# A change to a kernel

A Trainium2 kernel in raw Bass. Each change is traced through the code before it is run; then its result is given, and at the end why.

## The inputs

From the reference program:

~~~python
kernel_name = 'mk_perceiver_d1_seqx_r8_88a35f'
~~~

The reference program's inputs, by name, type and shape:

~~~text
x: float32 [16, 64, 256]
ctx_2048: float32 [16, 128, 256]
itok_BxS_0_1023: int32 [16, 64]
L0_xattn_W_kvc: float32 [256, 64]
L0_xattn_W_dq: float32 [256, 96]
L0_xattn_W_uq: float32 [96, 2048]
L0_xattn_W_qr: float32 [96, 1024]
L0_xattn_W_uk: float32 [64, 2048]
L0_xattn_W_kr: float32 [64, 64]
L0_xattn_W_uv: float32 [64, 2048]
L0_xattn_W_o: float32 [2048, 256]
L0_attn_W_qkv: float32 [768, 256]
L0_attn_b_qkv: float32 [768]
L0_attn_W_out: float32 [256, 256]
L0_attn_b_out: float32 [256]
L0_ffn_router_w: float32 [256, 64]
L0_ffn_router_bias: float32 [64]
L0_ffn_wg: float32 [64, 256, 64]
L0_ffn_wu: float32 [64, 256, 64]
L0_ffn_wd: float32 [64, 64, 256]
L0_ffn_swg: float32 [2, 256, 256]
L0_ffn_swu: float32 [2, 256, 256]
L0_ffn_swd: float32 [2, 256, 256]
~~~

## The kernel

This version passes the check below. Parts that the changes do not touch are left out, as marked.

~~~python
from contextlib import ExitStack
import concourse.bass as bass
from concourse import mybir
ALU = mybir.AluOpType
ACT = mybir.ActivationFunctionType
F32 = mybir.dt.float32
BF16 = mybir.dt.bfloat16
I32 = mybir.dt.int32
U32 = mybir.dt.uint32
AX = mybir.AxisListType
P = 128
NB, LQ, D = 16, 64, 256
LK = 128
N = NB * LQ
NT = N // P
BT = P // LQ
DC = D // P
H, HD = 16, 128
KVC, QC, R = 64, 96, 64
# ... lines 20 to 27 left out
E, F, TOPK = 64, 64, 4
NSH, HS = 2, 256
CAP = P
SLOTS = N * TOPK
NBLK = (SLOTS + E * (CAP - 1)) // CAP
QB = 4
QBUF = 4
NQ = -(-NBLK // (QB * QBUF)) * QBUF
# ... lines 36 to 53 stand in the diff
    with stack:
        def sb(name, shape, dt=F32):
            return stack.enter_context(nc.sbuf_tensor(name, shape, dt))
        def sem(name):
            return stack.enter_context(nc.semaphore(name))
        x_sb = sb("x_sb", [P, NT, D])
# ... lines 60 to 79 left out
        big = sb("big", [P, 8192 + H * HD])
# ... lines 81 to 84 left out
        ident = sb("ident", [P, P])
        ones_f = sb("ones_f", [P, P])
# ... lines 87 to 96 left out
        e_iota = sb("e_iota", [P, E])
        half_neg = sb("half_neg", [P, 1])
        stats = sb("stats", [P, 3, 6])
        held = sb("held", [P, 1])
        mv = sb("mv", [P, 3, 2])
        rstd = sb("rstd", [P, 3, 2])
        rn = sb("rn", [P, D])
# ... lines 104 to 118 left out
        held_p = sb("held_p", [P, NT])
# ... lines 120 to 132 left out
        logit = sb("logit", [P, NT, E])
        biased = sb("biased", [P, E])
# ... lines 135 to 141 stand in the diff
        row_s = sb("row_s", [P, 3, NT])
        silu = sb("silu", [P, 2, 512])
        hid = sb("hid", [P, 2, 512])
        hidT = sb("hidT", [P, 2, 512])
        GW = 512 * DC
        shared = big[:, 0:3 * GW]
# ... lines 148 to 159 stand in the diff
        spare = uqk_flat
# ... lines 161 to 167 stand in the diff
                 ON[:, :, :, :].rearrange("p a b c -> p (a b c)")]
# ... lines 169 to 175 stand in the diff
        def bank(b):
# ... lines 177 to 184 stand in the diff
        got = [sem(f"got{k}") for k in range(GB)]
        ld_x, ld_ctx, ld_w1, ld_w2, ld_small, ld_late, st_out = (sem(n) for n in (
            "ld_x", "ld_ctx", "ld_w1", "ld_w2", "ld_small", "ld_late", "st_out"))
        zeroed, consts, masks, mask_step = (sem(n) for n in ("zeroed", "consts", "masks", "mask_step"))
        su_pe, su_ev = sem("su_pe"), sem("su_ev")
        names = """x_stat x_aggr x_veps x_rstd x_norm x_nT_pe x_nT x_ctxT_pe x_ctxT x_kvT_pe x_kvT
            x_qcT_pe x_qcT x_kr_pe x_krb x_kr x_kvn_pe x_kvn x_q_pe x_q x_qr_pe x_sin0 x_sin1 x_qn0 x_qn1 x_qt_pe0 x_qt_pe1 x_qt_pe2 x_qt_pe3 x_qt0 x_qt1 x_qt2 x_qt3
            x_s0_pe x_s1_pe x_mx0 x_mx1 x_sub0 x_sub1 x_exp0 x_exp1
            x_pl0_pe x_ph0_pe x_pl1_pe x_ph1_pe x_pl0 x_ph0 x_pl1 x_ph1
            x_o0_pe x_o1_pe x_rec0 x_rec1 x_on0 x_on1 x_ot0_pe x_ot1_pe x_ot0 x_ot1 x_y_pe x_res
# ... lines 195 to 201 stand in the diff
        def done(eng, name, t):
            if isinstance(t, int) and t < 0:
                return
            eng.wait_ge(S[name], t + 1)
        ZEROS = NBLK * CAP * D // P // ZW
# ... lines 207 to 221 left out
        SETUP = 8
        block = stack.enter_context(nc.Block())
# ... lines 224 to 230 stand in the diff
                    steps[(kind, what)](tiles[kind])
        def run_tiles(eng, steps):
            interleave(steps, 0, None, None)
            interleave(steps, 1, 0, None)
            with eng.Fori(2, NT) as t:
                interleave(steps, t, t - 1, t - 2)
            interleave(steps, None, NT - 1, NT - 2)
            interleave(steps, None, None, NT - 1)
        def halves(buf):
            return buf[:, 0:GW], buf[:, GW:2 * GW], buf[:, 2 * GW:3 * GW].rearrange("p (n d) -> p n d", d=D)
        def run_quads(eng, step):
# ... lines 242 to 246 left out
            for g in range(NQ - QBUF, NQ):
                step(g, g % QBUF, g // QBUF)
        def shared_hidden(eng, ops, u):
            k = u % 2
# ... lines 251 to 261 stand in the diff
            sp.dma_start(ctx_sb[:, :, :], ctxr[0]).then_inc(ld_ctx, 16)
            sp.dma_start(st_uqT, w_uqT).then_inc(ld_w1, 16)
            sp.dma_start(st_kuvT[:, 0, :, :], w_ukuvT[:, 0, :, :]).then_inc(ld_w1, 16)
            sp.dma_start(w_qr_sb[:, :], w_qr).then_inc(ld_w1, 16)
            sp.dma_start(st_kuvT[:, 1, :, :], w_ukuvT[:, 1, :, :]).then_inc(ld_late, 16)
            sp.dma_start(w_o_sb, w_o.rearrange("(h p) d -> p h d", p=HD)).then_inc(ld_late, 16)
            sp.dma_start(w_qkvT[:, :, :], w_qkv_T).then_inc(ld_late, 16)
            sp.dma_start(w_outT[:, :, :], w_out_T).then_inc(ld_late, 16)
            sp.dma_start(bqk_sb[:, :], b_qk).then_inc(ld_late, 16)
            sp.dma_start(bv_sb[:, :], b_v.rearrange("(o d) -> o d", o=1).to_broadcast([P, D])).then_inc(ld_late, 16)
            sp.dma_start(bout_sb[:, :], b_out.rearrange("(o d) -> o d", o=1).to_broadcast([P, D])).then_inc(ld_late, 16)
# ... lines 273 to 291 stand in the diff
                    done(sp, "q_xT_pe", g - QBUF)
                sp.dma_start(x_blk[k].rearrange("p (j d) -> p j d", j=QB),
                             xs.rearrange("(g j p) d -> g p j d", j=QB, p=P)[g]).then_inc(ld_tok[k], 16)
# ... lines 295 to 316 left out
        def _(pool):
# ... lines 318 to 322 left out
            g.memset(half_neg[:, :], -0.5).then_inc(zeroed, 1)
            g.memset(kv_nat[:, :, KVC:KVC + 1], 1.0).then_inc(consts, 1)
            g.memset(v_nat[:, :, 2 * SD:2 * SD + 1], 1.0).then_inc(consts, 1)
            g.iota(key_iota[:, :], pattern=[[1, LK]], base=0, channel_multiplier=0,
                   allow_small_or_imprecise_dtypes=True).then_inc(consts, 1)
# ... lines 328 to 336 stand in the diff
                            base=0, pattern=[[-1, P]], channel_multiplier=1).then_inc(consts, 1)
            for b in range(BT):
                g.affine_select(out=pick[:, b, :, :], in_=pick[:, b, :, :], compare_op=ALU.not_equal,
                                fill=1.0, base=-LQ * b, pattern=[[0, 2], [-1, LQ]],
                                channel_multiplier=1).then_inc(consts, 1)
            g.affine_select(out=causal[:, :, :], in_=causal[:, :, :], compare_op=ALU.is_ge,
                            fill=NEG, base=0, pattern=[[-LQ, BT], [-1, LQ]],
                            channel_multiplier=1).then_inc(consts, 1)
            g.affine_select(out=head_of[:, :], in_=ones_f[:, 0:P // SD], compare_op=ALU.is_ge,
                            fill=0.0, base=0, pattern=[[-SD, P // SD]],
                            channel_multiplier=1).then_inc(mask_step, 1)
            pool.wait_ge(mask_step, 1)
            g.affine_select(out=head_of[:, :], in_=head_of[:, :], compare_op=ALU.is_ge,
                            fill=0.0, base=SD - 1, pattern=[[SD, P // SD]],
                            channel_multiplier=-1).then_inc(consts, 1)
            def x_rstd(t):
                done(pool, "x_veps", t)
                g.tensor_tensor(rstd[:, 0, 1:2], rstd[:, 0, 0:1], half_neg[:, :], ALU.pow).then_inc(S["x_rstd"], 1)
            def x_qn(t):
# ... lines 356 to 358 left out
            def a_rstd(t):
                done(pool, "a_veps", t)
                g.tensor_tensor(rstd[:, 1, 1:2], rstd[:, 1, 0:1], half_neg[:, :], ALU.pow).then_inc(S["a_rstd"], 1)
            def a_qbd(t):
# ... lines 363 to 371 left out
            def a_resb(t):
# ... lines 373 to 375 left out
                if isinstance(t, int) and t == 0:
                    pool.wait_ge(ld_late, 16 * LATE)
                g.tensor_tensor(x_sb[:, t, :], x_sb[:, t, :], bout_sb[:, :], ALU.add).then_inc(S["a_resb"], 1)
# ... lines 379 to 399 stand in the diff
                               y_blk[k].rearrange("p (j d) -> p j d", j=QB)).then_inc(st_y[k], 16)
            run_quads(pool, store_quad)
            for k in range(QBUF):
                pool.wait_ge(st_y[k], 16 * (NQ // QBUF))
            for n in range(TOPK * NT):
                t, j = divmod(n, TOPK)
# ... lines 406 to 412 stand in the diff
            def turned_key_weights():
                dve.wait_ge(ld_w2, 48)
                v.tensor_scalar(w_kr_rot[:, 0:HALF], w_kr_sb[:, HALF:R], -1.0, None, ALU.mult).then_inc(masks, 1)
# ... lines 416 to 422 stand in the diff
                dist2 = rt_b[:, :, :].rearrange("p h r -> p (h r)").rearrange("p (t k) -> p t k", t=NT)
                v.tensor_tensor(dist, key_iota[:, :].unsqueeze(1).to_broadcast([P, NT, LK]),
                                seg_f[:, :].unsqueeze(2).to_broadcast([P, NT, LK]), ALU.subtract).then_inc(masks, 1)
                dve.wait_ge(masks, 4)
                v.tensor_scalar(dist2, dist, 0.0, NEG, ALU.is_gt, ALU.mult).then_inc(masks, 1)
                v.tensor_scalar(dist, dist, float(-LOOKBACK), NEG, ALU.is_lt, ALU.mult).then_inc(masks, 1)
# ... lines 429 to 431 left out
            def keep(n, formed):
                _, dst, src = formed
                dve.wait_ge(su_pe, n + 1)
                v.tensor_copy(dst, src).then_inc(su_ev, 1)
            def s_uvo(g):
# ... lines 437 to 464 left out
                v.tensor_copy(xnT[:, :, :], bank(1)[:, 0:DC * P].rearrange("p (c n) -> p c n", c=DC)).then_inc(S["x_nT"], 1)
# ... lines 466 to 468 left out
                v.tensor_copy(qcT[:, :], bank(3)[0:QC, 0:P]).then_inc(S["x_qcT"], 1)
# ... lines 470 to 511 left out
            def x_on(t, b):
                banks = ((1, 4), (3, 0))[b]
                done(dve, f"x_o{b}_pe", t)
                for n, k in enumerate(banks):
                    o = bank(k)[:, 0:4 * (KVC + 1)].rearrange("p (h c) -> p h c", h=4)
                    v.reciprocal(x_rec[:, b, 4 * n:4 * n + 4], o[:, :, KVC]).then_inc(S[f"x_rec{b}"], 1)
                dve.wait_ge(S[f"x_rec{b}"], 2 * t + 2)
                done(dve, f"x_ot{b}_pe", t - 1)
                for n, k in enumerate(banks):
                    o = bank(k)[:, 0:4 * (KVC + 1)].rearrange("p (h c) -> p h c", h=4)
                    last = v.tensor_tensor(ON[:, b, 4 * n:4 * n + 4, :], o[:, :, 0:KVC],
                                           x_rec[:, b, 4 * n:4 * n + 4].unsqueeze(2).to_broadcast([P, 4, KVC]), ALU.mult)
                last.then_inc(S[f"x_on{b}"], 1)
# ... lines 525 to 527 left out
                v.tensor_tensor(x_sb[:, t, :], x_sb[:, t, :], bank(4)[:, 0:D], ALU.add).then_inc(S["x_res"], 1)
# ... lines 529 to 535 left out
                v.tensor_copy(anT[:, :, :], bank(5)[:, 0:DC * P].rearrange("p (c n) -> p c n", c=DC)).then_inc(S["a_nT"], 1)
# ... lines 537 to 564 left out
            def a_res(t):
                done(dve, "a_y_pe", t)
                done(dve, "a_resb", t)
                v.tensor_tensor(x_sb[:, t, :], x_sb[:, t, :], bank(6)[:, 0:D], ALU.add).then_inc(S["a_res"], 1)
            def r_norm(t):
                def step(n, ins):
                    ins.then_inc(S["r_pick"], 1)
                    dve.wait_ge(S["r_pick"], PICKS * t + n)
                done(dve, "a_res", t)
                v.memset(held[:, :], 0.0)
                step(1, v.bn_stats(stats[:, 2, :], x_sb[:, t, :]))
                v.memset(held[:, :], 0.0)
                step(2, v.bn_aggr(mv[:, 2, :], stats[:, 2, :]))
# ... lines 578 to 584 stand in the diff
                def step(n, ins):
                    ins.then_inc(S["r_pick"], 1)
                    dve.wait_ge(S["r_pick"], PICKS * t + n)
                done(dve, "r_l_pe", t)
                if isinstance(t, int) and t == 0:
                    dve.wait_ge(ld_r, 32)
                    dve.wait_ge(su_ev, SETUP)
                logits_t = bank(7)[:, D:D + E]
                v.tensor_copy(logit[:, t, :], logits_t).then_inc(S["r_pick"], 1)
                step(6, v.tensor_tensor(biased[:, :], logits_t, rb_sb[:, :], ALU.add))
                v.memset(held[:, :], 0.0)
                step(7, v.max(top_v[:, :], biased[:, :]))
                v.memset(held[:, :], 0.0)
                step(8, v.max_index(top_i[:, :], top_v[:, :], biased[:, :]))
# ... lines 599 to 606 stand in the diff
                ("x", 6): x_kr, ("a", 3): a_v, ("x", 8): x_rope, ("a", 4.5): a_soft,
# ... lines 608 to 614 stand in the diff
                ins.then_inc(route, 1)
# ... lines 616 to 673 stand in the diff
                done(dve, "q_hT_pe", g - 1)
                up = bank(2).rearrange("p (j w f) -> p j w f", j=QB, w=2)[:, :, 1, :]
                v.tensor_tensor(hid_q, sil_q.unsqueeze(2).to_broadcast([P, QB, 2, F]),
                                up.unsqueeze(2).to_broadcast([P, QB, 2, F]), ALU.mult).then_inc(S["q_hid"], 1)
# ... lines 678 to 697 left out
        def _(act):
# ... lines 699 to 706 left out
            def x_ctxT(t):
                done(act, "x_ctxT_pe", t)
                done(act, "x_kvT_pe", t - 1)
                s.copy(ctxT[:, :, :, :], bank(0).rearrange("p (c b k) -> p c b k", c=DC, b=BT)).then_inc(S["x_ctxT"], 1)
            def x_kvT(t):
                done(act, "x_kvT_pe", t)
                done(act, "x_s1_pe", t - 1)
                s.copy(KK[0:KVC, :, :], bank(2)[0:KVC, 0:BT * LK].rearrange("p (b k) -> p b k", b=BT)).then_inc(S["x_kvT"], 1)
            def x_kvn(t):
# ... lines 716 to 722 stand in the diff
                done(act, "x_qt_pe3", t - 1)
                s.copy(QN[:, :, 0:KVC], ps[:, 2:4, :].rearrange("p a (h c) -> p (a h) c", c=KVC)).then_inc(S["x_q"], 1)
            def x_qt(t):
# ... lines 726 to 738 left out
            def x_ot(t, b):
                done(act, f"x_ot{b}_pe", t)
                done(act, "x_y_pe", t - 1)
                s.copy(OT[:, :, :, b, :], bank((1, 2)[b]).rearrange("p (k r q) -> p k r q", k=H // 4, r=2)).then_inc(S[f"x_ot{b}"], 1)
            def a_qk(t):
# ... lines 744 to 763 left out
            def a_ot(t):
                done(act, "a_ot_pe", t)
                done(act, "a_y_pe", t - 1)
                s.copy(aOT[:, :, :, :], bank(5)[:, 0:2 * P].rearrange("p (b r q) -> p r b q", b=BT, r=2)).then_inc(S["a_ot"], 1)
            def r_T(t):
                done(act, "r_T_pe", t)
                done(act, "r_l_pe", t - 1)
# ... lines 771 to 795 stand in the diff
                done(act, "q_up_pe", g - 1)
                s.copy(xT_q.rearrange("p (a n) -> p a n", a=2), ps[:, 0:2, :]).then_inc(S["q_xT"], 1)
            def quad(g, k, i):
                done(act, "q_up_pe", g)
                done(act, "q_hid", g - 1)
                gate = bank(2).rearrange("p (j w f) -> p j w f", j=QB, w=2)[:, :, 0, :]
                s.activation(sil_q, gate, ACT.Silu).then_inc(S["q_silu"], 1)
# ... lines 803 to 805 left out
            run_quads(act, quad)
# ... lines 807 to 813 stand in the diff
                for dst, a, b in formed[0]:
                    last = m.matmul(dst, a, b, start=True, stop=True)
                last.then_inc(su_pe, 1)
            def s_uvo(g):
# ... lines 818 to 823 left out
            def x_ctxT(t):
# ... lines 825 to 830 left out
            def x_nT(t):
# ... lines 832 to 836 left out
            def x_kvT(t):
# ... lines 838 to 888 left out
            def x_s(t, b):
                if b == 0:
                    done(pe, "x_kr", t)
                    if isinstance(t, int) and t == 0:
                        pe.wait_ge(masks, 7)
                for a in range(2):
                    if b == 0:
                        done(pe, f"x_qt{2 * a}", t)
                        done(pe, f"x_qt{2 * a + 1}", t)
                    for h in range(4):
                        p = 4 * a + h
                        m.matmul(bank(2 * b + a)[:, h * LK:(h + 1) * LK],
                                 QT[:, b, 2 * p:2 * p + 2, :], KK[:, b, :], start=(h == 0), stop=False,
                                 skip_group_check=True)
                    last = m.matmul(bank(2 * b + a), pick[:, b, :, :],
                                    neg_mask[:, t, :].unsqueeze(1).to_broadcast([P, 4, LK]),
                                    start=False, stop=True, skip_group_check=True)
                last.then_inc(S[f"x_s{b}_pe"], 1)
            def x_p(t, b):
                done(pe, f"x_exp{b}", t)
                if b == 1:
                    done(pe, "x_ph0", t)
                lo, hi = ((4, 0), (0, 2))[b]
                for name, k, p0 in ((f"x_pl{b}_pe", lo, 0), (f"x_ph{b}_pe", hi, 4)):
                    for h in range(4):
                        last = tr(bank(k)[:, h * P:(h + 1) * P], xp[:, b, p0 + h, :])
                    last.then_inc(S[name], 1)
            def x_o(t, b):
                done(pe, f"x_pl{b}", t)
                done(pe, f"x_ph{b}", t)
                w = KVC + 1
                for n, k in enumerate(((1, 4), (3, 0))[b]):
                    for h in range(4):
                        last = m.matmul(bank(k)[:, h * w:(h + 1) * w], xpT[:, b, 4 * n + h, :], kv_nat[:, b, :],
                                        start=True, stop=True)
                last.then_inc(S[f"x_o{b}_pe"], 1)
            def x_ot(t, b):
                done(pe, f"x_on{b}", t)
                for k in range(H // 4):
                    last = tr(bank((1, 2)[b])[:, k * P:(k + 1) * P], ON[:, b, 2 * k:2 * k + 2, :])
                last.then_inc(S[f"x_ot{b}_pe"], 1)
# ... lines 930 to 953 left out
            def a_v(t):
# ... lines 955 to 959 left out
            def a_s(t):
                pe.wait_ge(S["a_qbd"], 4 * t + 4)
                done(pe, "a_k", t)
                for b in range(BT):
                    for p in range(HPAIR):
                        c, h = divmod(2 * p, P // SD)
                        m.matmul(bank(5 + b)[:, p * LQ:(p + 1) * LQ], qbd[:, b, c, h:h + 2, :],
                                 kT[:, c, b * LQ:(b + 1) * LQ], start=(p == 0), stop=False,
                                 skip_group_check=True)
# ... lines 969 to 972 left out
            def a_p(t):
                done(pe, "a_exp", t)
                done(pe, "a_v", t)
                if not isinstance(t, int) or t > 0:
                    pe.wait_ge(S["r_pick"], PICKS * (t - 1) + 6)
# ... lines 978 to 980 left out
                    last.then_inc(S[name], 1)
# ... lines 982 to 987 stand in the diff
                    for p in range(HPAIR):
# ... lines 989 to 991 left out
            def a_ot(t):
# ... lines 993 to 996 left out
            def a_y(t):
                done(pe, "a_ot", t)
                for par in range(2):
                    last = m.matmul(bank(6)[:, 0:D], aOT[:, par, :, :], w_outT[:, par, :],
                                    start=(par == 0), stop=(par == 1))
                last.then_inc(S["a_y_pe"], 1)
            def r_T(t):
                pe.wait_ge(S["r_pick"], PICKS * t + 4)
                done(pe, "a_v", t + 1) if not (isinstance(t, int) and t == NT - 1) else None
                if isinstance(t, int) and t == 0:
                    pe.wait_ge(ld_r, 32)
                odd_even = rn[:, :].rearrange("p (n c) -> p c n", c=DC)
                for c in range(DC):
                    last = tr(bank(7)[:, c * P:(c + 1) * P], odd_even[:, c, :])
                last.then_inc(S["r_T_pe"], 1)
            def r_l(t):
                pe.wait_ge(S["r_T"], 2 * t + 2)
                for c in range(DC):
# ... lines 1015 to 1047 stand in the diff
                done(pe, "f_hid", u)
                done(pe, "f_hT", u - 1)
# ... lines 1050 to 1078 stand in the diff
            def turn_tokens(g, k, i):
                pe.wait_ge(ld_tok[k], 16 * (i + 1))
# ... lines 1081 to 1137 left out
    ins = np.concatenate([wg.reshape(E, P, DC, F), wu.reshape(E, P, DC, F)], axis=3).reshape(E, P, 2 * DC * F)
    down = wd.reshape(E, F, 2, D // 2).transpose(0, 2, 1, 3).reshape(E, P, D // 2)
# ... lines 1140 to 1143 left out
    turned = lambda w, width: w.reshape(width, H, HD).transpose(2, 1, 0)
# ... lines 1145 to 1176 left out
~~~

## The check

Each version is built for the chip and then run in the instruction-level simulator with its race detector on. The run must end, and the outputs must be finite and agree with the reference within bounds. A version can fail by a data race, a semaphore race, a deadlock, NaN or inf, wrong values, a read of memory that it has not written, or a refusal by the build. The simulator fills memory that was never written with NaN and refuses most reads of bytes that still belong to an earlier tile.

## Change 1, to the kernel above

~~~diff
--- before.py
+++ after.py
@@ -36,18 +36,19 @@
 NBLK = NQ * QB
 WROW = 2 * DC * F + D // 2
 GB = 4
-EID_STEPS = 5 + 2 * (E.bit_length() - 1) + 5
-SUB_STEPS = EID_STEPS + 1 + 2 * TOPK + 2
+SUB_STEPS = 2
 GATE_STEPS = SUB_STEPS + 4 + 2 * TOPK
-RANKS_AT, EID_AT = 1, 3
 LATE = 8
-LEAD = 2
 ORDER = [("x", 1), ("b", 1), ("y", 18), ("b", 2), ("x", 2), ("a", 0), ("x", 3), ("x", 4), ("a", 0.5),
-         ("b", 3), ("x", 5), ("x", 6), ("x", 7), ("a", 1), ("x", 8), ("a", 2), ("s", 0), ("a", 3),
-         ("x", 9), ("s", 1), ("x", 10), ("b", 4), ("s", 2), ("x", 11), ("a", 4), ("x", 12), ("b", 5),
-         ("s", 3), ("a", 4.5), ("x", 12.5), ("x", 14), ("b", 6), ("x", 13), ("a", 4.7), ("a", 5),
-         ("x", 16), ("x", 15), ("a", 6), ("x", 17), ("b", 7)]
-PICKS = 11
+         ("b", 3), ("e", 4), ("x", 5), ("x", 6), ("x", 7), ("a", 1), ("e", 0), ("x", 8), ("a", 2), ("s", 0),
+         ("a", 3), ("x", 9), ("s", 1), ("x", 10), ("b", 4), ("e", 1), ("s", 2), ("x", 11), ("a", 4),
+         ("x", 12), ("b", 5), ("s", 3), ("a", 4.5), ("x", 12.5), ("x", 14), ("b", 6), ("e", 5), ("e", 2),
+         ("x", 13), ("a", 4.7), ("a", 5), ("b", 7), ("x", 16), ("x", 15), ("e", 3), ("b", 8), ("a", 6),
+         ("b", 9), ("x", 17)]
+E_FIRST = 4
+E_LAST = 6
+PICKS = 12
+WAVES = 12
 def build(nc, x, ctx, seg, w_kvc, w_dq, w_uqT, w_qr, w_ukuvT, w_kr, w_o, w_qkv_T, b_qk, b_v,
           w_out_T, b_out, router_w, router_b, w_exp, swg, swu, swd, rope_k, rope_q, out, xs, ys):
     stack = ExitStack()
@@ -135,7 +136,6 @@
         comb = sb("comb", [P, NT, E])
         chosen = sb("chosen", [P, NT, E])
         picked = sb("picked", [P, NT, E])
-        slot_of = sb("slot_of", [P, NT, E])
         top_v = sb("top_v", [P, 8])
         top_i = sb("top_i", [P, 8], U32)
         top_f = sb("top_f", [P, 8])
@@ -148,12 +148,19 @@
         part_iota = sb("part_iota", [P, 1])
         tri = sb("tri", [P, P], BF16)
         ones_b = sb("ones_b", [P, P], BF16)
-        slot_f = sb("slot_f", [P, TOPK, NT])
-        slot_u = sb("slot_u", [P, TOPK, NT], U32)
+        slot_f = sb("slot_f", [P, TOPK])
+        slot_u = sb("slot_u", [P, NT, TOPK], U32)
         gate_j = sb("gate_j", [P, TOPK, NT])
-        cnt_i = sb("cnt_i", [P, 2, E], I32)
-        cnt_f = sb("cnt_f", [P, 3, E])
-        eid_col = sb("eid_col", [P, 1])
+        slot_now = sb("slot_now", [P, TOPK], U32)
+        taken = sb("taken", [P, 3 * E + 2])
+        tokens_of, room_of, last_of = (taken[:, E * n:E * n + E] for n in range(3))
+        blocks_all = taken[:, 3 * E:3 * E + 1]
+        eid_col = taken[:, 3 * E + 1:3 * E + 2]
+        wk = sb("wk", [P, 12, E])
+        sum_1 = sb("sum_1", [P, 1])
+        chosen_now = sb("chosen_now", [P, E], BF16)
+        block_1 = sb("block_1", [P, 1])
+        e_scaled = sb("e_scaled", [P, E])
         eid_i = sb("eid_i", [1, P], I32)
         uqk_flat = w_qkvT[:, :, :].rearrange("p c n -> p (c n)")
         w_blk = big[:, 3 * GW:3 * GW + QBUF * QB * WROW].rearrange("p (k j n) -> p k j n", k=QBUF, j=QB)
@@ -161,7 +168,6 @@
         sil_q = spare[:, 0:QB * F].rearrange("p (j f) -> p j f", j=QB)
         hid_q = spare[:, 256:256 + 2 * QB * F].rearrange("p (j r f) -> p j r f", j=QB, r=2)
         hT_q = spare[:, 768:768 + QB * P]
-        chosen_b = sb("chosen_b", [P, NT, E], BF16)
         ZW = 2048
         zeros = big[:, 3 * GW:3 * GW + ZW]
         x_blk = [QT_flat[:, 1024:2048], xpT_flat[:, 0:1024], xpT_flat[:, 1024:2048],
@@ -169,7 +175,6 @@
         y_blk = [QN_flat[:, 0:1024], QN_flat[:, 1024:2048], QT_flat[:, 0:1024],
                  OT[:, :, :, :, :].rearrange("p a b c d -> p (a b c d)")]
         xT_q = rt_b[:, :, :].rearrange("p h r -> p (h r)")
-        x3 = big[:, 5120:5120 + NT * D].rearrange("p (t d) -> p t d", t=NT)
         is_all = big[:, 7168:7168 + NT * TOPK * E].rearrange("p (t j e) -> p t j e", j=TOPK, t=NT)
         y_got = uvo_sb[:, :, :, :].rearrange("p a b c -> p (a b c)")[:, 0:GB * D].rearrange("p (k d) -> p k d", k=GB)
         ps = stack.enter_context(nc.psum_tensor("ps", [P, 8, 512], F32))
@@ -177,8 +182,8 @@
             return ps[:, b, :]
         ld_r = sem("ld_r")
         ld_shared, zero_done, scattered = (sem(n) for n in ("ld_shared", "zero_done", "scattered"))
-        route, route_ex, rank_pe, eid_pe, slots_ready, eid_ready, chosen_ready = (sem(n) for n in (
-            "route", "route_ex", "rank_pe", "eid_pe", "slots_ready", "eid_ready", "chosen_ready"))
+        route, route_ex, eid_pe, eid_ready = (sem(n) for n in (
+            "route", "route_ex", "eid_pe", "eid_ready"))
         ld_tok = [sem(f"ld_tok{k}") for k in range(QBUF)]
         ld_exp = [sem(f"ld_exp{k}") for k in range(QBUF)]
         st_y = [sem(f"st_y{k}") for k in range(QBUF)]
@@ -195,7 +200,7 @@
             a_stat a_aggr a_veps a_rstd a_norm a_nT_pe a_nT a_qk_pe a_q a_k a_qbd a_v_pe a_v
             a_s_pe a_mx a_sub a_exp a_pl_pe a_ph_pe a_pl a_ph a_o_pe a_rec a_on a_ot_pe a_ot
             a_y_pe a_res a_resb
-            r_pick r_rstd r_keep r_T_pe r_T r_l_pe""".split()
+            r_pick r_slot r_rank_pe r_rstd r_T_pe r_T r_l_pe""".split()
         names += ["f_gu_pe", "f_silu", "f_hid", "f_hT_pe", "f_hT", "f_y_pe", "f_acc", "q_xT_pe", "q_xT",
                   "q_up_pe", "q_silu", "q_hid", "q_hT_pe", "q_hT", "q_down_pe", "q_y", "combined"]
         S = {n: sem(n) for n in names}
@@ -224,7 +229,11 @@
         def interleave(steps, t_x, t_a, t_b):
             tiles = {"x": t_x, "y": t_a, "a": t_a, "b": t_b}
             for kind, what in ORDER:
-                if kind == "s":
+                if kind == "e":
+                    first = t_a is not None
+                    if t_x is None and kind in steps and first == (what < E_FIRST):
+                        steps[kind](what)
+                elif kind == "s":
                     if t_a is None and kind in steps and t_x == 0:
                         steps[kind](what)
                 elif tiles[kind] is not None and (kind, what) in steps:
@@ -251,11 +260,11 @@
             done(eng, "f_silu", u)
             done(eng, "f_hT_pe", u - 2)
             done(eng, "f_hid", u - 1)
-            ops.tensor_tensor(hid[:, k, :], silu[:, k, :], bank(2 + k), ALU.mult).then_inc(S["f_hid"], 1)
+            ops.tensor_tensor(hid[:, k, :], silu[:, k, :], bank(2), ALU.mult).then_inc(S["f_hid"], 1)
         def shared_result(eng, ops, u):
             done(eng, "f_y_pe", u)
             done(eng, "f_acc", u - 1)
-            ops.tensor_tensor(x_sb[:, u, :], x_sb[:, u, :], bank(6)[:, 0:D],
+            ops.tensor_tensor(x_sb[:, u, :], x_sb[:, u, :], bank(3)[:, 0:D],
                               ALU.add).then_inc(S["f_acc"], 1)
         @block.sync
         def _(sp):
@@ -273,19 +282,23 @@
             sp.dma_start(x_sb[:, 1:, :], xr[:, 1:, :]).then_inc(ld_late, 16)
             sp.dma_start(rb_sb[:, :], router_b.rearrange("(o e) -> o e", o=1).to_broadcast([P, E])).then_inc(ld_r, 16)
             sp.dma_start(rw_sb[:, :, :], router_w.rearrange("(p c) e -> p c e", c=DC)).then_inc(ld_r, 16)
-            with sp.Fori(1, NT) as t:
+            def load_ctx(t):
                 done(sp, "x_ctxT_pe", t - 1)
                 sp.dma_start(ctx_sb[:, :, :], ctxr[t]).then_inc(ld_ctx, 16)
-            sp.wait_ge(su_ev, SETUP)
+            load_ctx(1)
+            sp.wait_ge(su_ev, SETUP + 1)
+            xs_flat = xs.rearrange("(p r) d -> p (r d)", p=P)
+            for n in range(ZEROS):
+                sp.dma_start(xs_flat[:, n * ZW:(n + 1) * ZW], zeros).then_inc(zero_done, 16)
+                if n == ZEROS // 2:
+                    load_ctx(2)
             gate, up, down = halves(shared)
             for dst, src in ((gate, swg), (up, swu)):
                 sp.dma_start(dst.rearrange("p (s n) -> p s n", s=NSH),
                              src.rearrange("s (p c) h -> p s (c h)", c=DC)).then_inc(ld_shared, 16)
             sp.dma_start(down, swd.rearrange("s (n p) d -> p (s n) d", p=P)).then_inc(ld_shared, 16)
-            sp.wait_ge(su_ev, SETUP + 1)
-            xs_flat = xs.rearrange("(p r) d -> p (r d)", p=P)
-            for n in range(ZEROS):
-                sp.dma_start(xs_flat[:, n * ZW:(n + 1) * ZW], zeros).then_inc(zero_done, 16)
+            with sp.Fori(3, NT) as t:
+                load_ctx(t)
             picks = [sp.alloc_register(f"expert{j}") for j in range(QB)]
             def load_tokens(g, k):
                 if g_not_first(g):
@@ -328,9 +341,14 @@
             g.iota(e_iota[:, :], pattern=[[1, E]], base=0, channel_multiplier=0,
                    allow_small_or_imprecise_dtypes=True).then_inc(consts, 1)
             g.memset(ones_b[:, :], 1.0).then_inc(zeroed, 1)
+            g.memset(taken[:, :], 0.0).then_inc(consts, 1)
+            g.iota(block_1[:, :], pattern=[[0, 1]], base=CAP, channel_multiplier=CAP,
+                   allow_small_or_imprecise_dtypes=True).then_inc(consts, 1)
             g.iota(part_iota[:, :], pattern=[[0, 1]], base=0, channel_multiplier=1,
                    allow_small_or_imprecise_dtypes=True).then_inc(consts, 1)
             pool.wait_ge(zeroed, 6)
+            pool.wait_ge(consts, 7)
+            g.tensor_scalar(e_scaled[:, :], e_iota[:, :], 1.0 / CAP, None, ALU.mult).then_inc(consts, 1)
             g.affine_select(out=tri[:, :], in_=ones_b[:, :], compare_op=ALU.is_ge, fill=0.0,
                             base=-1, pattern=[[1, P]], channel_multiplier=-1).then_inc(consts, 1)
             g.affine_select(out=ident[:, :], in_=ident[:, :], compare_op=ALU.not_equal, fill=1.0,
@@ -379,21 +397,16 @@
             def r_rstd(t):
                 pool.wait_ge(S["r_pick"], PICKS * t + 3)
                 g.tensor_tensor(rstd[:, 2, 1:2], rstd[:, 2, 0:1], half_neg[:, :], ALU.pow).then_inc(S["r_rstd"], 1)
-            def r_keep(t):
-                pool.wait_ge(S["r_pick"], PICKS * t + 4)
+            def r_scatter(t):
                 if isinstance(t, int) and t == 0:
-                    pool.wait_ge(su_ev, SETUP)
-                g.tensor_copy(x3[:, t, :], rn[:, :]).then_inc(S["r_keep"], 1)
-            run_tiles(pool, {("b", 3): r_rstd, ("b", 5): r_keep, ("x", 1): x_rstd, ("x", 8): x_qn,
-                             ("a", 0): a_rstd, ("a", 2): a_qbd, ("a", 3): a_resb})
-            pool.wait_ge(zero_done, 16 * ZEROS)
-            pool.wait_ge(slots_ready, 1)
-            done(pool, "r_keep", NT - 1)
-            for t in range(NT):
+                    pool.wait_ge(zero_done, 16 * ZEROS)
+                pool.wait_ge(S["r_slot"], WAVES * t + WAVES)
                 for j in range(TOPK):
                     g.indirect_dma_start(
-                        out=xs, out_offset=bass.IndirectOffsetOnAxis(ap=slot_u[:, j, t:t + 1], axis=0),
-                        in_=x3[:, t, :], in_offset=None).then_inc(scattered, 16)
+                        out=xs, out_offset=bass.IndirectOffsetOnAxis(ap=slot_now[:, j:j + 1], axis=0),
+                        in_=rn[:, :], in_offset=None).then_inc(scattered, 16)
+            run_tiles(pool, {("b", 3): r_rstd, ("b", 9): r_scatter, ("x", 1): x_rstd, ("x", 8): x_qn,
+                             ("a", 0): a_rstd, ("a", 2): a_qbd, ("a", 3): a_resb})
             def store_quad(gq, k, _):
                 done(pool, "q_y", gq)
                 pool.dma_start(ys.rearrange("(g j p) d -> g p j d", j=QB, p=P)[gq],
@@ -406,7 +419,7 @@
                 done(pool, "combined", n - GB)
                 g.indirect_dma_start(
                     out=y_got[:, n % GB, :], out_offset=None, in_=ys,
-                    in_offset=bass.IndirectOffsetOnAxis(ap=slot_u[:, j, t:t + 1], axis=0)).then_inc(got[n % GB], 16)
+                    in_offset=bass.IndirectOffsetOnAxis(ap=slot_u[:, t, j:j + 1], axis=0)).then_inc(got[n % GB], 16)
         @block.vector
         def _(dve):
             v = nc.vector
@@ -416,7 +429,7 @@
                 v.tensor_copy(w_kr_rot[:, HALF:R], w_kr_sb[:, 0:HALF]).then_inc(masks, 1)
             def band_masks():
                 dve.wait_ge(ld_small, 48)
-                dve.wait_ge(consts, 11)
+                dve.wait_ge(consts, 14)
                 v.tensor_copy(seg_f[:, :], seg_i[:, :]).then_inc(masks, 1)
                 dve.wait_ge(masks, 3)
                 dist = xp[:, 0, :, :].rearrange("p h k -> p (h k)").rearrange("p (t k) -> p t k", t=NT)
@@ -578,7 +591,8 @@
                 step(3, v.tensor_scalar(rstd[:, 2, 0:1], mv[:, 2, 1:2], EPS, None, ALU.add))
                 done(dve, "r_rstd", t)
                 done(dve, "r_T_pe", t - 1)
-                done(dve, "r_keep", t - 1)
+                if not isinstance(t, int) or t > 0:
+                    dve.wait_ge(scattered, 16 * TOPK * t)
                 v.tensor_scalar(rn[:, :], x_sb[:, t, :], mv[:, 2, 0:1], rstd[:, 2, 1:2],
                                 ALU.subtract, ALU.mult).then_inc(S["r_pick"], 1)
             def r_choose(t):
@@ -599,8 +613,50 @@
                 step(9, v.tensor_copy(top_f[:, :], top_i[:, :]))
                 step(10, v.tensor_tensor(is_all[:, t, :, :], e_iota[:, :].unsqueeze(1).to_broadcast([P, TOPK, E]),
                                          top_f[:, 0:TOPK].unsqueeze(2).to_broadcast([P, TOPK, E]), ALU.is_equal))
-                v.tensor_reduce(chosen[:, t, :], is_all[:, t, :, :].rearrange("p j e -> p e j"), AX.X,
-                                ALU.add).then_inc(S["r_pick"], 1)
+                step(11, v.tensor_reduce(chosen[:, t, :], is_all[:, t, :, :].rearrange("p j e -> p e j"), AX.X,
+                                         ALU.add))
+                done(dve, "r_rank_pe", t - 1)
+                v.tensor_copy(chosen_now[:, :], chosen[:, t, :]).then_inc(S["r_pick"], 1)
+            def r_slots(t, part):
+                def wave(n, *ins):
+                    ins[-1].then_inc(S["r_slot"], 1)
+                    dve.wait_ge(S["r_slot"], WAVES * t + n)
+                local, add, cnt, rank, more, flag, ids, diff, over, slot, tmp = (wk[:, n, :] for n in range(11))
+                if part == 0:
+                    done(dve, "r_rank_pe", t)
+                    wave(1, v.tensor_copy(wk[:, 0:2, :], bank(6)[:, 0:2 * E].rearrange("p (a e) -> p a e", a=2)))
+                    wave(2, v.tensor_tensor(cnt, tokens_of, add, ALU.add),
+                         v.tensor_tensor(rank, tokens_of, local, ALU.add))
+                    wave(3, v.tensor_tensor(more, cnt, room_of, ALU.is_gt),
+                         v.tensor_copy(tokens_of, cnt),
+                         v.tensor_tensor(over, rank, room_of, ALU.is_ge),
+                         v.tensor_tensor(slot, rank, last_of, ALU.add))
+                    wave(4, v.tensor_scalar(flag, more, float(CAP), None, ALU.mult),
+                         v.tensor_tensor(slot, slot, room_of, ALU.subtract))
+                    wave(5, v.tensor_tensor(room_of, room_of, flag, ALU.add))
+                    return
+                v.memset(held[:, :], 0.0)
+                wave(6, v.tensor_tensor(tmp, flag, e_scaled[:, :], ALU.mult),
+                     v.tensor_tensor_scan(ids, ones_f[:, 0:E], flag, blocks_all, ALU.mult, ALU.add))
+                wave(7, v.tensor_copy(blocks_all, ids[:, E - 1:E]),
+                     v.tensor_tensor(diff, ids, last_of, ALU.subtract),
+                     v.scalar_tensor_tensor(tmp, ids, block_1[:, 0:1], tmp, ALU.is_equal, ALU.mult))
+                wave(8, v.scalar_tensor_tensor(over, diff, float(-CAP), over, ALU.add, ALU.mult),
+                     v.scalar_tensor_tensor(flag, flag, 1.0 / CAP, diff, ALU.mult, ALU.mult),
+                     v.tensor_reduce(sum_1[:, :], tmp, AX.X, ALU.add))
+                wave(9, v.tensor_tensor(slot, slot, over, ALU.add),
+                     v.tensor_tensor(last_of, last_of, flag, ALU.add),
+                     v.tensor_tensor(eid_col, eid_col, sum_1[:, :], ALU.add))
+                row_slots = picked[:, 0:TOPK, :]
+                wave(10, v.tensor_tensor(row_slots, is_all[:, t, :, :],
+                                         slot.unsqueeze(1).to_broadcast([P, TOPK, E]), ALU.mult))
+                wave(11, v.tensor_reduce(slot_f[:, :], row_slots, AX.X, ALU.add))
+                v.tensor_copy(slot_u[:, t, :], slot_f[:, :])
+                v.tensor_copy(slot_now[:, :], slot_f[:, :]).then_inc(S["r_slot"], 1)
+            def e_beat(u):
+                shared_hidden(dve, v, u)
+                if u >= 2:
+                    shared_result(dve, v, u - 2)
             run_tiles(dve, {
                 "s": s_uvo,
                 ("x", 1): x_norm, ("x", 2): x_nT, ("a", 0): a_stats, ("x", 4): x_qcT, ("a", 0.5): a_norm, ("a", 1): a_nT,
@@ -608,7 +664,8 @@
                 ("x", 10): lambda t: x_soft(t, 0), ("x", 11): lambda t: x_soft(t, 1),
                 ("x", 12): lambda t: x_ph(t, 0), ("x", 14): lambda t: x_ph(t, 1),
                 ("x", 13): lambda t: x_on(t, 0), ("a", 6): a_on,
-                ("x", 15): lambda t: x_on(t, 1), ("b", 2): a_res, ("y", 18): x_res, ("b", 3): r_norm, ("b", 6): r_choose})
+                ("x", 15): lambda t: x_on(t, 1), ("b", 2): a_res, ("y", 18): x_res, ("b", 3): r_norm, ("b", 6): r_choose,
+                ("b", 8): lambda t: r_slots(t, 0), ("b", 9): lambda t: r_slots(t, 1), "e": e_beat})
             steps = [0]
             def link(ins):
                 steps[0] += 1
@@ -616,58 +673,23 @@
                 dve.wait_ge(route, steps[0])
             def over_e(a):
                 return a.unsqueeze(2).to_broadcast([P, NT, E])
-            dve.wait_ge(S["r_pick"], PICKS * NT)
-            v.tensor_copy(chosen_b[:, :, :], chosen[:, :, :]).then_inc(chosen_ready, 1)
-            for u in range(LEAD):
-                shared_hidden(dve, v, u)
-            dve.wait_ge(rank_pe, 1)
-            link(v.tensor_copy(cnt_i[:, 0, :], bank(5)[:, 0:E]))
-            link(v.tensor_scalar(cnt_i[:, 1, :], cnt_i[:, 0, :], CAP - 1, None, ALU.add))
-            link(v.tensor_scalar(cnt_i[:, 0, :], cnt_i[:, 1, :], CAP.bit_length() - 1, None, ALU.logical_shift_right))
-            link(v.tensor_copy(cnt_f[:, 2, :], cnt_i[:, 0, :]))
-            link(v.tensor_copy(cnt_f[:, 0, :], cnt_i[:, 0, :]))
-            src, step = 0, 1
-            while step < E:
-                dst = 1 - src
-                v.tensor_copy(cnt_f[:, dst, 0:step], cnt_f[:, src, 0:step]).then_inc(route, 1)
-                steps[0] += 1
-                link(v.tensor_tensor(cnt_f[:, dst, step:], cnt_f[:, src, step:], cnt_f[:, src, 0:E - step], ALU.add))
-                src, step = dst, 2 * step
-            ends = cnt_f[:, src, :]
-            firsts = cnt_f[:, 1 - src, :]
-            link(v.tensor_tensor(firsts, ends, cnt_f[:, 2, :], ALU.subtract))
-            link(v.tensor_scalar(cnt_f[:, 2, :], ends, part_iota[:, 0:1], None, ALU.is_le))
-            link(v.tensor_reduce(eid_col[:, :], cnt_f[:, 2, :], AX.X, ALU.add))
-            link(v.tensor_scalar(eid_col[:, :], eid_col[:, :], float(E - 1), None, ALU.min))
-            link(v.tensor_scalar(firsts, firsts, float(CAP), None, ALU.mult))
-            assert steps[0] == EID_STEPS, steps
-            link(v.tensor_tensor(slot_of[:, :, :], bank(7).rearrange("p (t e) -> p t e", t=NT),
-                                 firsts.unsqueeze(1).to_broadcast([P, NT, E]), ALU.add))
-            for j in range(TOPK):
-                link(v.tensor_tensor(picked[:, :, :], is_all[:, :, j, :], slot_of[:, :, :], ALU.mult))
-                link(v.tensor_reduce(slot_f[:, j, :], picked[:, :, :], AX.X, ALU.add))
-            v.tensor_copy(slot_u[:, :, :], slot_f[:, :, :]).then_inc(slots_ready, 1)
             dve.wait_ge(eid_pe, 1)
             v.tensor_copy(eid_i[:, :], bank(5)[0:1, 0:P]).then_inc(eid_ready, 1)
-            def shared_tile(u):
-                shared_hidden(dve, v, u)
-                shared_result(dve, v, u - 2)
-            shared_tile(LEAD)
             link(v.tensor_reduce(row_s[:, 0, :], logit[:, :, :], AX.X, ALU.max))
             link(v.tensor_tensor(logit[:, :, :], logit[:, :, :], over_e(row_s[:, 0, :]), ALU.subtract))
             assert steps[0] == SUB_STEPS, steps
-            shared_tile(LEAD + 1)
+            for u in range(E_LAST, NT):
+                e_beat(u)
             dve.wait_ge(route_ex, 1)
             link(v.tensor_tensor(comb[:, :, :], chosen[:, :, :], logit[:, :, :], ALU.mult))
             link(v.tensor_reduce(row_s[:, 1, :], comb[:, :, :], AX.X, ALU.add))
             link(v.reciprocal(row_s[:, 2, :], row_s[:, 1, :]))
             link(v.tensor_tensor(comb[:, :, :], comb[:, :, :], over_e(row_s[:, 2, :]), ALU.mult))
+            shared_result(dve, v, NT - 2)
             for j in range(TOPK):
-                shared_tile(LEAD + 2 + j)
                 link(v.tensor_tensor(picked[:, :, :], is_all[:, :, j, :], comb[:, :, :], ALU.mult))
                 link(v.tensor_reduce(gate_j[:, j, :], picked[:, :, :], AX.X, ALU.add))
-            assert steps[0] == GATE_STEPS and LEAD + 2 + TOPK == NT, steps
-            shared_result(dve, v, NT - 2)
+            assert steps[0] == GATE_STEPS, steps
             shared_result(dve, v, NT - 1)
             def quad(g, k, i):
                 done(dve, "q_silu", g)
@@ -716,7 +738,7 @@
                 done(act, "x_kvn_pe", t)
                 done(act, "x_o1_pe", t - 1)
                 if isinstance(t, int) and t == 0:
-                    act.wait_ge(consts, 11)
+                    act.wait_ge(consts, 14)
                 s.copy(kv_nat[:, :, 0:KVC], bank(1)[:, 0:BT * KVC].rearrange("p (b c) -> p b c", b=BT)).then_inc(S["x_kvn"], 1)
             def x_q(t):
                 done(act, "x_q_pe", t)
@@ -771,25 +793,27 @@
                 src = bank(7)[:, 0:D].rearrange("p (c n) -> p c n", c=DC)
                 s.copy(rnT[:, :, :], src).then_inc(S["r_T"], 1)
                 s.copy(xT[:, :, t, :], src).then_inc(S["r_T"], 1)
+            def turned(u):
+                done(act, "f_hT_pe", u)
+                done(act, "f_y_pe", u - 2)
+                s.copy(hidT[:, u % 2, :], bank(4)).then_inc(S["f_hT"], 1)
+            def e_beat(u):
+                done(act, "f_gu_pe", u)
+                done(act, "f_hid", u - 2)
+                s.activation(silu[:, u % 2, :], bank(u % 2), ACT.Silu).then_inc(S["f_silu"], 1)
+                if u > 0:
+                    turned(u - 1)
             run_tiles(act, {
+                "e": e_beat,
                 ("x", 1): x_ctxT, ("x", 3): x_kvT, ("a", 2): a_qk, ("x", 5): x_kvn, ("x", 7): x_q,
                 ("x", 9): x_qt, ("a", 4.7): a_exp, ("x", 10): lambda t: x_exp(t, 0),
                 ("x", 12.5): lambda t: x_exp(t, 1), ("a", 5): a_pl,
                 ("x", 12): lambda t: x_pl(t, 0), ("x", 14): lambda t: x_pl(t, 1),
                 ("b", 1): a_ot, ("b", 4): r_T, ("x", 16): lambda t: x_ot(t, 0), ("x", 17): lambda t: x_ot(t, 1)})
-            def turned(u):
-                done(act, "f_hT_pe", u)
-                done(act, "f_y_pe", u - 2)
-                s.copy(hidT[:, u % 2, :], bank(4)).then_inc(S["f_hT"], 1)
-            for u in range(NT):
-                done(act, "f_gu_pe", u)
-                done(act, "f_hid", u - 2)
-                s.activation(silu[:, u % 2, :], bank(u % 2), ACT.Silu).then_inc(S["f_silu"], 1)
-                if u > 0:
-                    turned(u - 1)
-                if u == LEAD + 1:
-                    act.wait_ge(route, SUB_STEPS)
-                    s.activation(logit[:, :, :], logit[:, :, :], ACT.Exp).then_inc(route_ex, 1)
+            act.wait_ge(route, SUB_STEPS)
+            s.activation(logit[:, :, :], logit[:, :, :], ACT.Exp).then_inc(route_ex, 1)
+            for u in range(E_LAST, NT):
+                e_beat(u)
             turned(NT - 1)
             def xT_copy(g):
                 done(act, "q_xT_pe", g)
@@ -807,7 +831,7 @@
         @block.tensor
         def _(pe):
             m = nc.tensor
-            pe.wait_ge(consts, 11)
+            pe.wait_ge(consts, 14)
             def tr(dst, src):
                 return m.transpose(dst, src, ident[0:src.shape[0], 0:src.shape[0]])
             def form(formed):
@@ -982,6 +1006,8 @@
             def a_o(t):
                 done(pe, "a_pl", t)
                 done(pe, "a_ph", t)
+                if not isinstance(t, int) or t > 0:
+                    pe.wait_ge(S["r_slot"], WAVES * (t - 1) + 1)
                 w = 2 * SD + 1
                 for b in range(BT):
                     rows = slice(LQ * b, LQ * b + LQ)
@@ -1015,33 +1041,26 @@
                     last = m.matmul(bank(7)[:, D:D + E], rnT[:, c, :], rw_sb[:, c, :],
                                     start=(c == 0), stop=(c == DC - 1))
                 last.then_inc(S["r_l_pe"], 1)
-            run_tiles(pe, {
-                "s": s_uvo,
-                ("x", 1): x_ctxT, ("x", 2): x_nT, ("a", 1): a_nT, ("x", 3): x_kvT, ("x", 4): x_qcT,
-                ("a", 2): a_qk, ("x", 5): x_kvn, ("x", 6): x_kr, ("x", 7): x_q, ("a", 3): a_v,
-                ("x", 8): x_qr, ("a", 4): a_s, ("x", 9): x_qt, ("x", 10): lambda t: x_s(t, 0),
-                ("a", 5): a_p, ("x", 11): lambda t: x_s(t, 1), ("a", 6): a_o,
-                ("x", 12): lambda t: x_p(t, 0), ("b", 1): a_ot, ("x", 13): lambda t: x_o(t, 0),
-                ("b", 2): a_y, ("b", 4): r_T, ("b", 5): r_l, ("x", 14): lambda t: x_p(t, 1), ("x", 15): lambda t: x_o(t, 1),
-                ("x", 16): lambda t: x_ot(t, 0), ("x", 17): lambda t: x_ot(t, 1), ("y", 18): x_y})
-            pe.wait_ge(ld_shared, 48)
             def up_products(u):
                 k = u % 2
+                if u == 0:
+                    pe.wait_ge(ld_shared, 48)
+                    done(pe, "x_res", NT - 1)
+                pe.wait_ge(S["r_T"], 2 * u + 2)
                 done(pe, "f_silu", u - 2)
-                done(pe, "f_hid", u - 2)
+                done(pe, "f_hid", u - 1)
                 gate, up, _ = halves(shared)
-                for w, b in ((gate, k), (up, 2 + k)):
+                for w, b in ((gate, k), (up, 2)):
                     w = w.rearrange("p (s c n) -> p c s n", s=NSH, c=DC)
                     for c in range(DC):
                         last = m.matmul(bank(b), xT[:, c, u, :], w[:, c, :, :], start=(c == 0), stop=(c == DC - 1))
                 last.then_inc(S["f_gu_pe"], 1)
             def down_products(u):
-                k = u % 2
                 done(pe, "f_hT", u)
                 done(pe, "f_acc", u - 1)
                 _, _, down = halves(shared)
                 for n in range(4):
-                    last = m.matmul(bank(6)[:, 0:D], hidT[:, k, n * P:(n + 1) * P], down[:, n, :],
+                    last = m.matmul(bank(3)[:, 0:D], hidT[:, u % 2, n * P:(n + 1) * P], down[:, n, :],
                                     start=(n == 0), stop=(n == 3))
                 last.then_inc(S["f_y_pe"], 1)
             def turn_hidden(u):
@@ -1050,29 +1069,31 @@
                 for n in range(4):
                     last = tr(bank(4)[:, n * P:(n + 1) * P], hid[:, u % 2, n * P:(n + 1) * P])
                 last.then_inc(S["f_hT_pe"], 1)
-            def ranks():
-                pe.wait_ge(chosen_ready, 1)
-                m.matmul(bank(7), tri[:, :], chosen_b[:, :, :], start=True, stop=False, skip_group_check=True)
-                for t in range(NT - 1):
-                    later = NT - 1 - t
-                    m.matmul(bank(7)[:, (t + 1) * E:], ones_b[:, :],
-                             chosen_b[:, t, :].unsqueeze(1).to_broadcast([P, later, E]),
-                             start=False, stop=(t == NT - 2), skip_group_check=True)
-                for t in range(NT):
-                    last = m.matmul(bank(5)[:, 0:E], ones_b[:, :], chosen_b[:, t, :],
-                                    start=(t == 0), stop=(t == NT - 1))
-                last.then_inc(rank_pe, 1)
-            for u in range(NT):
+            def e_beat(u):
                 up_products(u)
-                if u == RANKS_AT:
-                    ranks()
-                if u == EID_AT:
-                    pe.wait_ge(route, EID_STEPS)
-                    m.matmul(bank(5)[0:1, 0:P], eid_col[:, :], ident[:, :], start=True, stop=True).then_inc(eid_pe, 1)
                 if u >= 2:
                     down_products(u - 2)
                 if u >= 1:
                     turn_hidden(u - 1)
+            def r_rank(t):
+                pe.wait_ge(S["r_pick"], PICKS * t + 12)
+                done(pe, "a_res", t)
+                m.matmul(bank(6)[:, 0:E], tri[:, :], chosen_now[:, :], start=True, stop=True)
+                m.matmul(bank(6)[:, E:2 * E], ones_b[:, :], chosen_now[:, :],
+                         start=True, stop=True).then_inc(S["r_rank_pe"], 1)
+            run_tiles(pe, {
+                "s": s_uvo, "e": e_beat, ("b", 7): r_rank,
+                ("x", 1): x_ctxT, ("x", 2): x_nT, ("a", 1): a_nT, ("x", 3): x_kvT, ("x", 4): x_qcT,
+                ("a", 2): a_qk, ("x", 5): x_kvn, ("x", 6): x_kr, ("x", 7): x_q, ("a", 3): a_v,
+                ("x", 8): x_qr, ("a", 4): a_s, ("x", 9): x_qt, ("x", 10): lambda t: x_s(t, 0),
+                ("a", 5): a_p, ("x", 11): lambda t: x_s(t, 1), ("a", 6): a_o,
+                ("x", 12): lambda t: x_p(t, 0), ("b", 1): a_ot, ("x", 13): lambda t: x_o(t, 0),
+                ("b", 2): a_y, ("b", 4): r_T, ("b", 5): r_l, ("x", 14): lambda t: x_p(t, 1), ("x", 15): lambda t: x_o(t, 1),
+                ("x", 16): lambda t: x_ot(t, 0), ("x", 17): lambda t: x_ot(t, 1), ("y", 18): x_y})
+            pe.wait_ge(S["r_slot"], WAVES * NT)
+            m.matmul(bank(5)[0:1, 0:P], eid_col, ident[:, :], start=True, stop=True).then_inc(eid_pe, 1)
+            for u in range(E_LAST, NT):
+                e_beat(u)
             down_products(NT - 2)
             turn_hidden(NT - 1)
             down_products(NT - 1)
~~~

### Trace

1. The diff, in order.
- Constants: `SUB_STEPS = 2`, `PICKS = 12`, `WAVES = 12`, a new `ORDER` with kinds "e", "b" 7, 8, 9.
- Buffers: `slot_of`, `cnt_*`, `chosen_b`, `x3` go; `taken`, `wk`, `slot_now`, `chosen_now`, `block_1`, `e_scaled` come.
- Semaphores: `r_keep`, `rank_pe`, `slots_ready`, `chosen_ready` go; `r_slot`, `r_rank_pe` come.
- Shared expert: up product in bank 2, result in bank 3.
- SP: zero DMAs of `xs` and `load_ctx` interleaved, shared weights after the zeros.
- Pool: three more `consts`, `r_scatter` inside `run_tiles` in place of the scatter loop after it.
- DVE: `r_slots`, `e_beat`. ACT: `e_beat`. PE: `r_rank`, `e_beat`, a wait in `a_o`, the `eid_col` product after the loop.

2. `consts` by hand: kv_nat 1, v_nat 2, key_iota 3, e_iota 4, taken 5, block_1 6, part_iota 7. `pool.wait_ge(consts, 7)` therefore covers e_iota before `e_scaled` (8). Then tri 9, ident 10, two picks 12, causal 13, head_of 14. The waits for 14 match.

3. `r_pick` per tile: stats 1, aggr 2, veps 3, rn 4, logit 5, biased 6, max 7, max_index 8, top_f 9, is_all 10, chosen 11, chosen_now 12. `PICKS = 12`, and `r_rank` waits `PICKS * t + 12`. Closed.

4. Slot arithmetic. `more` marks cnt > room and `flag` is CAP there. A tile adds at most 128 tokens to an expert, so one new block is enough. For rank < room the slot is rank + last - room. For rank >= room, wave 8 gives over = diff - CAP and wave 9 adds it, so the slot is rank - room + ids - CAP, the new block's start plus the offset. `block_1` is CAP(p+1), which equals the inclusive scan for block p, so `eid_col[p]` receives e. The values are small integers, exact in fp32. Each wave waits for the previous one; wave 12 is the increment of the `slot_now` copy. Does the bare `slot_u` copy lack a signal? It precedes the signalled copy on the strict FIFO Vector queue, and the gather comes much later. No fault appears in the numbers.

5. Reuse of `rn` and `slot_now`. `r_norm(t)` waits `scattered >= 16 * TOPK * t`: 0 for tile 0, 64 for tile 1, 448 for tile 7. Each tile adds four increments of 16, so the full count means that all earlier scatters ended. `slot_now` is rewritten after that wait. Closed.

6. Shared beats. In `interleave(None, 7, 6)` `first` is true and e 0..3 run; in `(None, None, 7)` e 4, 5 run; 6 and 7 follow. `up_products(0)` waits for `x_res` of tile 7, after which x no longer uses banks 0 to 4. x_res stands early in that same pass on DVE, before e 0, so no cycle forms. Bank 2 is reused after `f_hid` of u-1 and bank 3 after `f_acc` of u-1. Closed on the printed lines.

7. Bank 6. `r_rank` waits `a_res(t)` and `r_pick` 12, which follows `a_soft` in DVE order. `a_o(t)` waits `r_slot` 12(t-1)+1, so the wave 1 read is over before it writes. Whether the left-out lines of `a_p` put a result into bank 6 is not printed.

8. Zeroing of `xs` against the scatter. N = 1024, NBLK = 96, so ZEROS = 96·128·256/128/2048 = 12. SP writes the twelve slices with `.then_inc(zero_done, 16)`. The old wait, `pool.wait_ge(zero_done, 16 * ZEROS)`, was unconditional before the scatter. Now it is:
`if isinstance(t, int) and t == 0: pool.wait_ge(zero_done, 16 * ZEROS)`.
Which t does `("b", 9)` receive? `run_tiles` calls (0, None, None), where b is None; (1, 0, None), where b is None; then `with eng.Fori(2, NT) as t: interleave(steps, t, t - 1, t - 2)`, where tile 0 of b is the loop value t - 2; then the integers 6 and 7. The b step never receives the integer 0. The loop variable is no Python int, as the `isinstance` tests in `done` and in `r_norm` presuppose. So the wait is never emitted.

9. Does another chain order them? `r_scatter` waits only `r_slot` 12, from DVE, which comes from PE's rank product of tile 0 during loop trip t = 2. PE's context input in that trip is ctx tile 2. SP issues `load_ctx(2)` at n == 6, after slices 0..6 and before slices 7..11. Even if a later DMA on the SP queue were taken to finish after the earlier ones, slices 7..11 would stay open. `load_ctx(3)` follows all slices, but trip 3 comes after the first scatter. The Trainium skill's DMA page says that nothing orders DMAs across engines or queues except the completion semaphore.

10. Do the bytes overlap? `xs_flat` puts 96 rows on each of 128 partitions, and slice n covers rows 8n..8n+7 of each 96. Slices 7..11 cover rows 56..95 of every 96. Tile 0 scatters 512 rows into one block of 128 rows for each chosen expert, filled from its first row; block 2 starts at row 256 = 2·96 + 64, within rows 56..95 of its 96. The scatter by Pool and the zero write by SP hit the same DRAM bytes with no order between them. If a zero landed last, a token row would be lost.

11. The same guard shape stands over `ld_r` in `r_choose` and `r_T` of the passing code. Those loads are issued before `load_ctx(1)`, whose arrival is waited for well before b begins, so a queue-order view could cover them. It cannot cover slices 7..11.

12. The `su_ev` wait. SP now reaches `SETUP + 1` after `load_ctx(1)`. The s steps run in the pass of x tile 0, so they need only ctx 0. Where the ninth increment is made is left out. No cycle is shown.

13. Weighing. Counts, slot arithmetic, reuse of `rn` and the shared beats close. The zero fill against the first scatters has lost its only wait, because the guard is false in every call. In simulated time the fill may well end first, so the values could come out right, but a race detector should report the pair. The forecast is a data race on `xs`. The doubt is whether the detector sees the indirect write as unordered.

Verdict before the run: it fails with a data race (chance of passing: 33 in 100).

### Result

The version failed with a data race.

~~~text
RaceCondition: Single-core race (core 0)
WRITE(expert_tokens) without proper synchronization with prior op WRITE(expert_tokens) that updates zero_done to 144, but this WRITE only waited on zero_done >= 112. Both are SDMA packets (numbered per (queue, engine) ring, over the whole run, in the order their producers registered them): prior is packets on HWDGE queue of SP (qSPDynamicHW) engines 0,1,2,3,4,5,6,7,8,9,10,11,12,13,14,15 (#24 on engine 0); current is packet #0 on SWDGE queue 0 (qPoolDynamic) engine 0: different DMA queues, and nothing but a waited semaphore orders packets across queues. Remedy: wait the earlier DMA's semaphore  [cut]
Prior Instruction I-79 :  SP DMACopy out=[dt.float32@expert_tokens_set+16384:[[24576, 128], [1, 2048]]] in=[dt.float32@big_set+3072:[[10240, 128], [1, 2048]]] queue=qSPDynamicHW mode=Copy oob_is_err=True cce_op=AluOpType.bypass single_packet=False ant_dge_precooked=True  update:S[zero_done]+=16
Current Instruction I-657 :  PL DMACopy out=[dt.float32@expert_tokens_set:[[256, 12288], [1, 256]]] in=[dt.float32@rn_set:[[256, 128], [1, 256]], dt.uint32@slot_now_set:[[4, 128], [1, 1]], R[Pool_last_index_655]] queue=qPoolDynamic mode=Copy oob_is_err=True cce_op=AluOpType.bypass single_packet=False ant_dge_precooked=False  update:S[scattered]+=16
  F
~~~

## Trying a fix

Steps 8 to 10 found this. `expert_tokens` is `xs`; I-79, offset 16384, is zero slice 8, raising `zero_done` to 144. I-657 is a scatter knowing only 112, slices 0 to 6. The never-true guard must go, likewise over `ld_r` in `r_choose` and `r_T`.

~~~diff
--- before.py
+++ after.py
@@ -399,6 +399,5 @@
                 g.tensor_tensor(rstd[:, 2, 1:2], rstd[:, 2, 0:1], half_neg[:, :], ALU.pow).then_inc(S["r_rstd"], 1)
             def r_scatter(t):
-                if isinstance(t, int) and t == 0:
-                    pool.wait_ge(zero_done, 16 * ZEROS)
+                pool.wait_ge(zero_done, 16 * ZEROS)
                 pool.wait_ge(S["r_slot"], WAVES * t + WAVES)
                 for j in range(TOPK):
@@ -601,7 +600,6 @@
                     dve.wait_ge(S["r_pick"], PICKS * t + n)
                 done(dve, "r_l_pe", t)
-                if isinstance(t, int) and t == 0:
-                    dve.wait_ge(ld_r, 32)
-                    dve.wait_ge(su_ev, SETUP)
+                dve.wait_ge(ld_r, 32)
+                dve.wait_ge(su_ev, SETUP)
                 logits_t = bank(7)[:, D:D + E]
                 v.tensor_copy(logit[:, t, :], logits_t).then_inc(S["r_pick"], 1)
@@ -1030,6 +1028,5 @@
                 pe.wait_ge(S["r_pick"], PICKS * t + 4)
                 done(pe, "a_v", t + 1) if not (isinstance(t, int) and t == NT - 1) else None
-                if isinstance(t, int) and t == 0:
-                    pe.wait_ge(ld_r, 32)
+                pe.wait_ge(ld_r, 32)
                 odd_even = rn[:, :].rearrange("p (n c) -> p c n", c=DC)
                 for c in range(DC):
~~~

Every scatter now waits for 192, all twelve slices. SP needs only tile 1's context product to pass `load_ctx(2)`, made before the loop, so no cycle forms. The `ld_r` total is 32, and SP already needs nine `su_ev` increments, so the other waits can be met. The remaining risk is a fault hidden by this race, above all bank 6 between the left-out lines of `a_p` and `r_rank`. A pass is more likely than not. Chance of passing: 77 in 100.

The patched version passed the check.

The pass, not run on a chip, bears out the cause: the patch cures the race, since every scatter waits for all twelve slices. Only the first scatters' overlap with the later slices goes, which the guarded wait was itself meant to forbid. The hunks over `ld_r` and `su_ev` were not tested alone, so neither is proven needed. The kernel before change 1 passed with the same never-true guards over those waits, so "must go" is shown only for the guard in `r_scatter`. The other printed first-tile guards, in `x_s`, `x_kvn`, `a_resb` and `up_products`, do receive the integer 0 and need no mending.

## Why change 1 failed

The deciding rule is in the message and in the Trainium skill's DMA page: only a waited completion semaphore orders DMAs on different queues. Before the change, the unconditional wait ahead of the scatter loop protected these lines. A chip has no such order either; a zero landing last would erase token rows. Whether timing would ever let that happen was not run.

The trace in hindsight. The forecast of the race was right, and for the real cause. Step 8 decided it by listing every value that `("b", 9)` receives; steps 9 and 10 found slices 7 to 11 open and the bytes shared. Recounted, these hold: ZEROS 12, `consts` 14, `r_pick` 12, `scattered` 448 before tile 7. The doubt in step 13, whether the detector treats the indirect write as unordered, is settled: it does. Step 7 left bank 6 in `a_p` and step 12 the ninth `su_ev` increment to left-out lines; the patched version's pass shows no fault at either in the simulator.

To carry over. When a wait moves from straight-line code into a pipelined step under a first-tile guard, list the values that step receives from prologue, loop and epilogue; if the first tile arrives as a loop value, the wait is never emitted.
